# Graph neural network: four message-passing layers over gathered edge records

A Trainium2 kernel in raw Bass, and a series of changes to it. Each change is traced through the code, then its result is given.

A setup list, ordered by `s_set`, computes degrees, ranks and loop counts, and gpsimd then gathers two edge windows per tile of 128 nodes. For each tile the vector block turns the windows into records through `record`, the tensor block transposes the edge types into PSUM, the scalar block copies them into `typT`, and sync stores both to DRAM; tiles with more than `SUPER` edges per node loop over extra supers. Four layers then walk the records in blocks of `SLOTS`: sync loads a record, gpsimd gathers table rows into `kv[s]`, vector and scalar form the weights in the first three layers, and the tensor block sums the slots into `acc_ps`. Two slots alternate by parity, and semaphores compared with counts held in registers order the engines, while `run_chain` applies the dense steps per tile and `scatter_rows` writes the next table.

## The inputs

The reference program's inputs, by name, type and shape:

~~~text
x: float32 [3125, 256]
src: int32 [100000]
dst: int32 [100000]
edge_type_64: int32 [100000]
edge_weight: float32 [100000]
L0_gnn_query_emb: float32 [256]
L0_gnn_Wq: float32 [256, 256]
L0_gnn_bq: float32 [256]
L0_gnn_Wk: float32 [256, 256]
L0_gnn_bk: float32 [256]
L0_gnn_Wv: float32 [256, 256]
L0_gnn_bv: float32 [256]
L0_gnn_rel_w: float32 [64, 64]
L0_gnn_Wo: float32 [256, 256]
L0_gnn_bo: float32 [256]
L0_gnn_gamma: float32 [256]
L0_gnn_beta: float32 [256]
L1_gnn_Wq: float32 [256, 256]
L1_gnn_bq: float32 [256]
L1_gnn_Wk: float32 [256, 256]
L1_gnn_bk: float32 [256]
L1_gnn_Wv: float32 [256, 256]
L1_gnn_bv: float32 [256]
L1_gnn_Wp: float32 [256, 256]
L1_gnn_bp: float32 [256]
L1_gnn_ln_g: float32 [256]
L1_gnn_ln_b: float32 [256]
L1_gnn_W1: float32 [1024, 256]
L1_gnn_b1: float32 [1024]
L1_gnn_W2: float32 [256, 1024]
L1_gnn_b2: float32 [256]
L2_gnn_W: float32 [256, 256]
L2_gnn_att_src: float32 [4, 64]
L2_gnn_att_dst: float32 [4, 64]
L2_gnn_bias: float32 [256]
L3_gnn_W_l: float32 [256, 256]
L3_gnn_b_l: float32 [256]
L3_gnn_W_r: float32 [256, 256]
~~~

## The kernel

This version passes the check below. Parts that the changes do not touch are left out, as marked.

~~~python
from contextlib import ExitStack
import concourse.bass as bass
from concourse import mybir
F32, BF16 = mybir.dt.float32, mybir.dt.bfloat16
I32, U32 = mybir.dt.int32, mybir.dt.uint32
ALU = mybir.AluOpType
ACT = mybir.ActivationFunctionType
X = mybir.AxisListType.X
P = 128
SLOTS = 8
SUPER = 64
WIN = 32
SUB = SUPER // SLOTS
BIG = 1e30
EPS = 1e-5
ROW = 520
REC = 2 * SLOTS
def gnn_kernel(nc, io, out):
    n_nodes, d = io["x"].shape
    n_edges = io["pairs"].shape[0] // 2 - WIN
    nt = -(-n_nodes // P)
    n_pad = nt * P
# ... lines 23 to 35 left out
    with ctx:
        def sb(name, shape, dt=F32):
            return ctx.enter_context(nc.sbuf_tensor(name, shape, dt))
        def ps(name):
            return ctx.enter_context(nc.psum_tensor(name, [P, 512], F32))
        def sem(name):
            return ctx.enter_context(nc.semaphore(name))
        def dram(name, shape, dt=F32):
            return nc.dram_tensor(name, shape, dt).ap()
# ... lines 45 to 162 left out
        L = {i: {n: ([sem(f"l{i}_{n}{s}") for s in range(2)] if n in ("rec", "typ", "gat") else sem(f"l{i}_{n}"))
# ... lines 164 to 179 left out
        def turn(c, srcs):
            def pe(e):
                for n, s in enumerate(srcs):
                    for k in range(kc):
                        i = e.transpose(ps_b[c][:, (n * kc + k) * P:(n * kc + k + 1) * P],
                                        s[:, k * P:(k + 1) * P], ident[:, :])
                return i
            m = len(srcs) * kc
            return [
                ("tensor", pe),
                ("scalar", lambda e: e.copy(tT[c][:, 0:m, :].rearrange("p k n -> p (k n)"), ps_b[c][:, 0:m * P])),
            ]
        def product(e, dst, pairs, bias=None, plus=None):
            todo = list(pairs)
            if bias is not None:
                at, row = bias
                todo.append((ones[at:at + 1, :], row))
            if plus is not None:
                todo.append((ident[:, :], plus))
            for n, (a, b) in enumerate(todo):
                i = e.matmul(dst, a, b, start=(n == 0), stop=(n == len(todo) - 1))
            return i
        def heads_view(ap, layer):
            return ap.rearrange("p (h c) -> p h c", h=heads[layer])
# ... lines 204 to 219 left out
                def pe(e):
                    product(e, ps_a[c][:, 0:2 * d], [(lhs[k], w[:, k, 0:2 * d]) for k in range(kc)], (at, b[:, 0:2 * d]))
                    return product(e, ps_b[c][:, 0:d], [(lhs[k], w[:, k, 2 * d:3 * d]) for k in range(kc)],
                                   (at, b[:, 2 * d:3 * d]))
# ... lines 224 to 244 left out
        def message_steps(layer, c, acc, floor_op, floor):
            a = heads_view(acc, layer)
            n, m = heads[layer], hd[layer]
            r = rden[c][:, 0:n]
            return [
                ("vector", lambda e: e.tensor_scalar(r, a[:, :, m], floor, None, floor_op)),
                ("vector", lambda e: e.reciprocal(r, r)),
                ("vector", lambda e: e.tensor_tensor(heads_view(tmp[c][:, :], layer), a[:, :, 0:m],
                                                     r.unsqueeze(2).to_broadcast([P, n, m]), ALU.mult)),
            ]
        def post_steps(layer, t, c):
# ... lines 256 to 265 left out
            if layer == 1:
                def up(e):
                    for f in range(fc):
                        bank = (ps_a if f < fc // 2 else ps_b)[c]
                        i = product(e, bank[:, (f % (fc // 2)) * P:(f % (fc // 2) + 1) * P],
                                    [(wf1[:, k, f * P:(f + 1) * P], lhs[k]) for k in range(kc)])
                    return i
                def gelu(e):
                    for f in range(fc):
                        bank = (ps_a if f < fc // 2 else ps_b)[c]
                        i = e.activation(h1T[:, f, :], bank[:, (f % (fc // 2)) * P:(f % (fc // 2) + 1) * P],
                                         ACT.Gelu, bias=bf1[:, f:f + 1])
                    return i
                return (message_steps(1, c, acc_ps[t % 2][:, 0:vw[1]], ALU.max, 1e-30) + turn(c, [m])
                        + [("tensor", lambda e: product(e, a, [(lhs[k], wp[:, k, :]) for k in range(kc)], (64, bp), h)),
                           ("scalar", lambda e: e.copy(x1[:, :], a))]
                        + ln_steps(c, x1[:, :], m, ACT.Identity)
                        + [("vector", lambda e: e.tensor_tensor(m, m, ln_g[:, :], ALU.mult)),
# ... lines 284 to 289 left out
            if layer == 2:
                return (message_steps(2, c, acc_sb[c][:, :], ALU.add, 1e-16)
                        + [("vector", lambda e: e.tensor_tensor(m, m, bias2[:, :], ALU.add)),
                           ("vector", lambda e: e.scalar_tensor_tensor(x, m, 0.0, x, ALU.max, ALU.add))])
            return ([("scalar", lambda e: e.activation(m, acc_ps[t % 2][:, 0:d], ACT.Copy, scale=rdeg[:, t:t + 1]))]
                    + turn(c, [m, h])
                    + [("tensor", lambda e: product(e, a, [(lhs[k], wl[:, k, :]) for k in range(kc)]
# ... lines 297 to 323 left out
        def run_chain(me, e, layer, t):
            for n in range(len(chain[layer, t])):
                run_step(me, e, layer, t, n)
        def start_chain(me, e, t):
            tiles = [t - 1, t] if t % 2 else [t] if t == nt - 1 else []
            for n in range(max([len(chain[-1, u]) for u in tiles], default=0)):
                for u in tiles:
                    run_step(me, e, -1, u, n)
        degp, below, total = ps_s[:, 0:nt], ps_s[:, 32:32 + nt], ps_s[:, 64:64 + nt]
        def degree_products(e):
            e.matmul(below, lower[:, :], deg, start=True, stop=True)
            return e.matmul(total, ones[:, :], deg, start=True, stop=True)
        nh2 = heads[2]
        setup = [
# ... lines 338 to 349 left out
            ("row3", "vector", lambda e: e.memset(rows[:, :, 3], 0.0)),
            ("keyT", "tensor", lambda e: e.transpose(ps_s[0:nt, 128:256], key, ident[:, :])),
            ("key", "vector", lambda e: e.tensor_copy(keyT[0:nt, :], ps_s[0:nt, 128:256])),
            ("rank", "vector", lambda e: e.tensor_copy(rank_u, rank_f)),
            ("query", "vector", lambda e: e.tensor_scalar(query[:, :], query[:, :], 0.1, None, ALU.mult)),
# ... lines 355 to 363 left out
        setup += [
# ... lines 365 to 367 left out
            ("base1", "vector", lambda e: e.tensor_scalar(base_f[:, 1, :], info_sb[:, :, 1], float(WIN), float(n_edges - 1),
                                                          ALU.add, ALU.min)),
            ("base", "vector", lambda e: e.tensor_copy(base_u, base_f)),
            ("rdeg0", "vector", lambda e: e.tensor_scalar(rdeg[:, :], info_sb[:, :, 2], 1.0, None, ALU.max)),
            ("rdeg", "vector", lambda e: e.reciprocal(rdeg[:, :], rdeg[:, :])),
            ("degT", "tensor", lambda e: e.transpose(ps_s[0:nt, 256:384], info_sb[:, :, 2], ident[:, :])),
            ("max", "vector", lambda e: e.tensor_reduce(maxT[0:nt, :], ps_s[0:nt, 256:384], X, ALU.max)),
            ("maxT", "tensor", lambda e: e.transpose(ps_s[0:1, 384:384 + nt], maxT[0:nt, :], ident[0:nt, 0:nt])),
            ("cnt1", "vector", lambda e: e.tensor_scalar(cnt_f[0:1, 0:nt], ps_s[0:1, 384:384 + nt], 1.0, float(SLOTS - 1),
                                                         ALU.max, ALU.add)),
            ("cnt2", "vector", lambda e: e.tensor_scalar(cnt_f[0:1, nt:2 * nt], cnt_f[0:1, 0:nt], float(SUPER - SLOTS), None,
                                                         ALU.add)),
            ("cnt3", "vector", lambda e: e.tensor_copy(counts[:, :], cnt_f[0:1, :])),
            ("cnt4", "vector", lambda e: e.tensor_scalar(counts[0:1, 0:nt], counts[0:1, 0:nt], SLOTS.bit_length() - 1, None,
                                                         ALU.arith_shift_right)),
            ("counts", "vector", lambda e: e.tensor_scalar(counts[0:1, nt:2 * nt], counts[0:1, nt:2 * nt],
                                                           SUPER.bit_length() - 1, None, ALU.arith_shift_right)),
        ]
        SET = {name: n + 1 for n, (name, _, _) in enumerate(setup)}
        def run_setup(me, e, a, b):
            for n in range(SET[a] - 1, SET[b]):
                _, who, f = setup[n]
                if who == me:
                    if n:
                        e.wait_ge(s_set, n)
                    f(e).then_inc(s_set, 1)
        def scatter_rows(e, layer, t):
            c = t % 2
            e.wait_ge(s_ep[c], ep_end[layer - 1, t])
            src = x_all[:, t, :] if layer == 4 else h_all[:, t, :] if layer == 3 else stage[layer][c][:, :]
            dst = out if layer == 4 else table[layer]
            e.indirect_dma_start(
                out=dst, out_offset=bass.IndirectOffsetOnAxis(ap=order[:, t:t + 1], axis=0), in_=src, in_offset=None,
                bounds_check=n_nodes - 1, oob_is_err=False).then_inc(s_tab[layer][c], 16)
        def table_written(e, layer):
            for c in range(2):
                e.wait_ge(s_tab[layer][c], 16 * len(range(c, nt, 2)))
        class Counts:
            def __init__(self, e):
                self.e = e
                mk = e.alloc_register
                self.parity, self.block, self.next, self.next2 = mk("parity"), mk("block"), mk("next"), mk("next2")
                self.dma = [mk("dma0"), mk("dma1")]
                self.gathers = [mk("gat0"), mk("gat1")]
                self.n, self.n_super, self.rec, self.rec_tile = mk("n"), mk("n_super"), mk("rec"), mk("rec_tile")
            def layer(self):
                e = self.e
                e.reg_mov(self.parity, 0)
                e.reg_mov(self.block, 1)
                e.reg_mov(self.next, 2)
                e.reg_mov(self.next2, 3)
                e.reg_mov(self.rec, 0)
                e.reg_mov(self.rec_tile, 0)
                for s in range(2):
                    e.reg_mov(self.dma[s], 16)
                    e.reg_mov(self.gathers[s], 16 * SLOTS)
            def blocks(self, t, body):
                e = self.e
                e.reg_load(self.n, counts[0:1, t:t + 1])
                with e.Fori(0, self.n) as i:
                    with e.If(e.snap(self.parity) < 1):
                        body(0, i)
                        self.done(0)
                    with e.Else():
                        body(1, i)
                        self.done(1)
            def done(self, s):
                e = self.e
                e.reg_mov(self.parity, 1 - s)
                e.reg_add(self.block, self.block, 1)
                e.reg_add(self.next, self.next, 1)
                e.reg_add(self.next2, self.next2, 1)
                e.reg_add(self.dma[s], self.dma[s], 16)
                e.reg_add(self.gathers[s], self.gathers[s], 16 * SLOTS)
                e.reg_add(self.rec, self.rec, 1)
        def settle(e, register):
            e.reg_add(register, register, 0)
        online = (0, 2)
        blk = ctx.enter_context(nc.Block())
        @blk.sync
        def _(e):
            dst = io["dst"]
            e.wait_ge(s_con, 1)
            e.dma_start(dst_i[0:P - 1, 0:epp], dst[0:(P - 1) * epp].rearrange("(p j) -> p j", j=epp)).then_inc(s_lde, 16)
            e.dma_start(dst_i[P - 1:P, 0:n_last], dst[(P - 1) * epp:n_edges].rearrange("(p j) -> p j", p=1)).then_inc(s_lde, 16)
            pieces = 8
            for i in range(pieces):
                a, b = i * n_edges // pieces, (i + 1) * n_edges // pieces
                e.dma_start(windows[a:b, :], bass.AP(io["pairs"].tensor, 2 * a, [[2, b - a], [1, 2 * WIN]])).then_inc(s_win, 16)
            n = 0
            def load(dst_ap, src_ap):
                nonlocal n
                e.dma_start(dst_ap, src_ap).then_inc(s_ldw, 16)
                n += 1
            def chunks(ap):
                return ap.rearrange("(k p) n -> p k n", p=P)
# ... lines 464 to 484 left out
            for i in range(4):
                e.dma_start(table[i][zero_row:zero_row + 1, :], zeros[0:1, 0:width[i]]).then_inc(s_zero, 16)
            e.wait_ge(s_set, SET["key"])
            e.dma_start(key_row, keyT[0:nt, :]).then_inc(s_dma, 16)
            e.wait_ge(s_dma, 16)
            e.dma_start(key_bc, bass.AP(key_row.tensor, 0, [[0, P], [1, n_pad]])).then_inc(s_dma, 16)
            e.wait_ge(s_info, 16 * nt)
            e.dma_start(info_sb[:, :, :], info.rearrange("(t p) c -> p t c", p=P)).then_inc(s_dma, 16)
            at, extra = e.alloc_register("rec_at"), e.alloc_register("extra")
            n_super, x16 = e.alloc_register("prep_n"), e.alloc_register("x_dma")
            e.wait_ge(s_set, SET["counts"])
            e.reg_mov(at, 0)
            e.reg_mov(extra, 1)
            def store(i, s):
                a = e.snap(at, min_val=0, max_val=(max_supers - 1) * SUB)
                e.dma_start(rec[bass.ds(a, SUB), :, :].rearrange("b p c -> p b c"), recb[i].bitcast(U32)).then_inc(s, 16)
                e.dma_start(types[bass.ds(a * SLOTS, SUPER), :], typT[i][0:SUPER, :]).then_inc(s, 16)
                e.reg_add(at, at, SUB)
            for t in range(nt):
                e.wait_ge(s_pv, t + 1)
                e.wait_ge(s_pa, t + 1)
                store(t % 2, s_ps[t % 2])
                e.reg_load(n_super, counts[0:1, nt + t:nt + t + 1])
                with e.If(e.snap(n_super) > 1):
                    with e.Fori(1, n_super):
                        e.wait_ge(x_vec, extra)
                        e.wait_ge(x_act, extra)
                        store(2, x_st)
                        e.reg_add(extra, extra, 1)
            e.reg_add(x16, extra, 0)
            e.reg_alu(x16, x16, 32, ALU.mult)
            for s in range(2):
# ... lines 517 to 520 left out
            for layer in range(4):
# ... lines 522 to 526 left out
                for t in range(nt):
                    def body(s, i):
                        e.wait_ge(sm["idx"], ct.block)
                        a = e.snap(ct.rec, min_val=0, max_val=max_supers * SUB - 1)
                        e.dma_start(rec_sb[s][:, :], rec[bass.ds(a, 1), :, :].rearrange("a p c -> (a p) c")).then_inc(sm["rec"][s], 16)
                        if layer == 0:
                            e.wait_ge(sm["rel"], ct.block)
                            e.dma_start(ty_sb[s][:, :],
                                        types.rearrange("(b j) n -> b (j n)", j=SLOTS)[bass.ds(a, 1), :]
                                        .to_broadcast([n_rel, SLOTS * P])).then_inc(sm["typ"][s], 16)
                    ct.blocks(t, body)
                    e.reg_load(ct.n_super, counts[0:1, nt + t:nt + t + 1])
                    e.reg_alu(ct.n_super, ct.n_super, SUB, ALU.mult)
                    e.reg_add(ct.rec_tile, ct.rec_tile, ct.n_super)
                    e.reg_mov(ct.rec, ct.rec_tile)
        @blk.gpsimd
        def _(e):
            e.iota(iota_i, [[1, P]], base=0, channel_multiplier=0).then_inc(s_iota, 1)
            e.iota(node_i, [[P, nt]], base=0, channel_multiplier=1).then_inc(s_iota, 1)
            for ap, v in ((ident, 0.0), (ones, 1.0), (lower, 1.0)):
                e.memset(ap[:, :], v).then_inc(s_prep, 1)
            e.wait_ge(s_prep, 3)
            e.affine_select(out=ident[:, :], in_=ident[:, :], compare_op=ALU.not_equal, fill=1.0, base=0,
                            pattern=[[-1, P]], channel_multiplier=1).then_inc(s_prep, 1)
            e.affine_select(out=lower[:, :], in_=lower[:, :], compare_op=ALU.is_ge, fill=0.0, base=-1,
                            pattern=[[1, P]], channel_multiplier=-1).then_inc(s_prep, 1)
            e.wait_ge(s_set, SET["rank"])
            for t in range(nt):
                e.indirect_dma_start(out=info, out_offset=bass.IndirectOffsetOnAxis(ap=rank_u[:, t:t + 1], axis=0),
                                     in_=rows[:, t, :], in_offset=None).then_inc(s_info, 16)
            e.wait_ge(s_set, SET["order"])
            for t in range(nt):
                e.indirect_dma_start(out=x_all[:, t, :], out_offset=None, in_=io["x"],
                                     in_offset=bass.IndirectOffsetOnAxis(ap=order[:, t:t + 1], axis=0),
                                     bounds_check=n_nodes - 1, oob_is_err=False).then_inc(s_x, 16)
            e.wait_ge(s_set, SET["counts"])
            e.wait_ge(s_win, 16 * 8)
            n_super, extra = e.alloc_register("prep_n"), e.alloc_register("extra")
            e.reg_mov(extra, 1)
            def gather_windows(i, idx, s):
                for a in range(2):
                    e.indirect_dma_start(out=win[i][:, a * 2 * WIN:(a + 1) * 2 * WIN], out_offset=None, in_=windows,
                                         in_offset=bass.IndirectOffsetOnAxis(ap=idx[a], axis=0)).then_inc(s, 16)
            for t in range(nt):
                if t >= 3:
                    e.wait_ge(s_pv, t - 2)
                gather_windows(t % 3, [base_u[:, a, t:t + 1] for a in range(2)], s_wg[t % 3])
                e.reg_load(n_super, counts[0:1, nt + t:nt + t + 1])
                with e.If(e.snap(n_super) > 1):
                    with e.Fori(1, n_super):
                        e.wait_ge(x_idx, extra)
                        settle(e, extra)
                        gather_windows(3, [cur_u[:, a:a + 1] for a in range(2)], x_win)
                        e.reg_add(extra, extra, 1)
                if t >= 1:
                    scatter_rows(e, 0, t - 1)
            scatter_rows(e, 0, nt - 1)
            ct = Counts(e)
            e.wait_ge(s_zero, 64)
            e.wait_ge(s_rec, 1)
            for layer in range(4):
                sm = L[layer]
                table_written(e, layer)
                e.sem_inc(sm["open"], 1)
                e.sem_inc(sm["done"], 2)
                ct.layer()
                for t in range(nt):
                    def body(s, i):
                        e.wait_ge(sm["done"], ct.block)
                        e.wait_ge(sm["rec"][s], ct.dma[s])
                        settle(e, ct.block)
                        for j in range(SLOTS):
                            e.indirect_dma_start(out=kv[s][:, j, 0:width[layer]], out_offset=None, in_=table[layer],
                                                 in_offset=bass.IndirectOffsetOnAxis(ap=rec_sb[s][:, j:j + 1], axis=0)
                                                 ).then_inc(sm["gat"][s], 16)
                        if layer in online:
                            with e.If(i < 1):
                                e.indirect_dma_start(out=kv[s][:, SLOTS, 0:width[layer]], out_offset=None, in_=table[layer],
                                                     in_offset=bass.IndirectOffsetOnAxis(ap=order_c[:, t:t + 1], axis=0)
                                                     ).then_inc(sm["own"], 16)
                    ct.blocks(t, body)
                    if t >= 1:
                        scatter_rows(e, layer + 1, t - 1)
                scatter_rows(e, layer + 1, nt - 1)
            table_written(e, 4)
        @blk.vector
        def _(e):
            e.memset(dst_i, -1).then_inc(s_con, 1)
            e.memset(zeros[:, :], 0.0).then_inc(s_con, 1)
            e.memset(x_all[:, nt - 1, :], 0.0)
            for i in range(3):
                for c in range(2):
                    e.memset(stage[i][c][:, :], 1.0)
            e.memset(one_col[:, :], 1.0)
            e.wait_ge(s_iota, 2)
            e.tensor_copy(iota_rep, iota_i.unsqueeze(2).to_broadcast([P, P, hb])).then_inc(s_vv, 1)
            e.tensor_copy(iota_s[:, :], iota_i[:, 0:SUPER]).then_inc(s_vv, 1)
            e.tensor_copy(node_f, node_i).then_inc(s_vv, 1)
            e.wait_ge(s_vv, 3)
            e.tensor_copy(pidx[:, :], node_f[:, 0:1]).then_inc(s_vv, 1)
            e.tensor_scalar(neg_pidx[:, :], node_f[:, 0:1], -1.0, None, ALU.mult).then_inc(s_vv, 1)
            e.wait_ge(s_lde, 32)
            e.tensor_scalar(dst_hi, dst_i, 7, None, ALU.arith_shift_right).then_inc(s_vv, 1)
            e.wait_ge(s_vv, 6)
            e.tensor_copy(hi_bf, dst_hi).then_inc(s_vv, 1)
            e.tensor_scalar(dst_i, dst_i, P - 1, None, ALU.bitwise_and).then_inc(s_vv, 1)
# ... lines 633 to 651 left out
            e.wait_ge(s_dma, 48)
            run_setup("vector", e, "order", "counts")
            vv = [9 + nt]
            def record(w, r, remaining, last, own_wait):
                pairs = win[w].rearrange("p (n c) -> p n c", c=2)
                ops = [
                    lambda: e.tensor_copy(src_f, pairs[:, :, 0]),
                    lambda: e.tensor_copy(typ_f[r], pairs[:, :, 1]),
                    lambda: e.tensor_scalar(valid, iota_s[:, :], remaining, None, ALU.is_lt),
                    lambda: e.scalar_tensor_tensor(src_f, src_f, -float(zero_row), valid, ALU.add, ALU.mult),
                    lambda: e.tensor_scalar(recb[r][:, :, SLOTS:REC], valid.rearrange("p (b j) -> p b j", j=SLOTS),
                                            BIG, -BIG, ALU.mult, ALU.add),
                    lambda: e.tensor_scalar(recb[r].bitcast(U32)[:, :, 0:SLOTS], src_f.rearrange("p (b j) -> p b j", j=SLOTS),
                                            float(zero_row), None, ALU.add),
                ]
                for n, f in enumerate(ops):
                    if n == len(ops) - 1:
                        f().then_inc(last, 1)
                    else:
                        f().then_inc(own_wait[0], 1)
                        own_wait[1](n + 1)
            extra, x32, n_super = e.alloc_register("extra"), e.alloc_register("x32"), e.alloc_register("prep_n")
            xv = e.alloc_register("xv")
            e.reg_mov(extra, 1); e.reg_mov(x32, 32); e.reg_mov(xv, 0)
            e.sem_inc(x_st, 32)
            for t in range(nt):
                e.wait_ge(s_wg[t % 3], 32 * (t // 3 + 1))
                if t >= 2:
                    e.wait_ge(s_ps[t % 2], 32 * (t // 2))
                    e.wait_ge(s_pt, t - 1)
                if t:
                    e.wait_ge(s_pv, t)
                base = vv[0]
                record(t % 3, t % 2, info_sb[:, t, 2:3], s_pv, (s_vv, lambda n: e.wait_ge(s_vv, base + n)))
                vv[0] += 5
                e.reg_load(n_super, counts[0:1, nt + t:nt + t + 1])
                with e.If(e.snap(n_super) > 1):
                    def small(f):
                        f().then_inc(x_vv, 1)
                        e.reg_add(xv, xv, 1)
                        e.wait_ge(x_vv, xv)
                        settle(e, xv)
                    small(lambda: e.tensor_scalar(rem_f, info_sb[:, t, 2:3], 0.0, None, ALU.add))
                    for a in range(2):
                        small(lambda: e.tensor_scalar(cur_f[:, a:a + 1], info_sb[:, t, 1:2], float(a * WIN), None, ALU.add))
                    with e.Fori(1, n_super):
                        e.wait_ge(x_st, x32)
                        small(lambda: e.tensor_scalar(rem_f, rem_f, -float(SUPER), None, ALU.add))
                        small(lambda: e.tensor_scalar(cur_f, cur_f, float(SUPER), None, ALU.add))
                        e.tensor_scalar(cur_u, cur_f, float(n_edges - 1), None, ALU.min).then_inc(x_idx, 1)
                        e.wait_ge(x_win, x32)
                        def own(n):
                            e.reg_add(xv, xv, 1)
                            e.wait_ge(x_vv, xv)
                        record(3, 2, rem_f, x_vec, (x_vv, own))
                        e.wait_ge(x_vec, extra)
                        e.reg_add(x32, x32, 32)
                        e.reg_add(extra, extra, 1)
                start_chain("vector", e, t)
            ct = Counts(e)
            for layer in range(4):
                sm = L[layer]
                ct.layer()
                if layer == 3:
                    for t in range(nt):
                        run_chain("vector", e, layer, t)
                    continue
                nh = heads[layer]
# ... lines 720 to 724 left out
                S, D = score[:, :, 0:nh], shifted[:, :, 0:nh]
                M = newmax[:, 0:nh]
                def per_head(ap, last):
                    return ap.unsqueeze(3).to_broadcast([P, ap.shape[1], nh, last])
                for t in range(nt):
                    if layer in online:
                        e.wait_ge(sm["g"], ct.block)
                        if layer == 0:
                            e.memset(S[:, SLOTS, :], -BIG)
                        else:
                            e.tensor_copy(S[:, SLOTS, :], selfm_all[:, t, :])
                    def body(s, i):
                        B = ct.block
                        e.wait_ge(sm["gat"][s], ct.gathers[s])
                        K = kv[s][:, 0:SLOTS, 0:d].rearrange("p j (h c) -> p j h c", h=nh)
                        if layer == 0:
                            e.wait_ge(sm["rel"], ct.next2)
                            e.tensor_tensor(K, K, rel_ps[:, :].rearrange("p (j c) -> p j c", j=SLOTS).unsqueeze(2)
                                            .to_broadcast([P, SLOTS, nh, hid]), ALU.add).then_inc(sm["a"], 1)
                            e.wait_ge(sm["a"], ct.next)
                        S8 = S[:, 0:SLOTS, :]
                        if layer < 2:
                            flat = kv[s][:, 0:SLOTS, 0:d]
                            e.tensor_tensor(flat, flat, q_all[:, t:t + 1, :].to_broadcast([P, SLOTS, d]), ALU.mult).then_inc(sm["b"], 1)
                            e.wait_ge(sm["b"], B)
                            e.tensor_reduce(S8, K, X, ALU.add).then_inc(sm["c"], 1)
                            e.wait_ge(sm["c"], B)
                        if layer == 1:
                            e.tensor_scalar(S8, S8, float(hd[1]) ** -0.5, 10.0, ALU.mult, ALU.min).then_inc(sm["d"], 1)
                            e.wait_ge(sm["d"], B)
                            e.tensor_scalar(D[:, 0:SLOTS, :], S8, -10.0, None, ALU.max).then_inc(sm["f"], 1)
                            e.sem_inc(sm["idx"], 1)
                        else:
                            if layer == 2:
                                e.tensor_tensor(S8, kv[s][:, 0:SLOTS, vw[2]:vw[2] + nh],
                                                adst_all[:, t:t + 1, :].to_broadcast([P, SLOTS, nh]), ALU.add).then_inc(sm["b"], 1)
                                e.wait_ge(sm["b"], B)
                                e.scalar_tensor_tensor(S8, S8, 0.2, S8, ALU.mult, ALU.max).then_inc(sm["c"], 1)
                                e.wait_ge(sm["c"], B)
                            mask = rec_sb[s][:, SLOTS:REC].bitcast(F32).unsqueeze(2).to_broadcast([P, SLOTS, nh])
                            e.tensor_tensor(S8, S8, mask, ALU.add).then_inc(sm["idx"], 1)
                            e.wait_ge(sm["idx"], ct.next2)
                            e.tensor_reduce(M, S.rearrange("p j h -> p h j"), X, ALU.max).then_inc(sm["e"], 1)
                            e.wait_ge(sm["e"], B)
                            e.tensor_tensor(D, S, M.unsqueeze(1).to_broadcast([P, SLOTS + 1, nh]), ALU.subtract).then_inc(sm["f"], 1)
                            e.wait_ge(sm["f"], B)
                            e.tensor_copy(S[:, SLOTS, :], M).then_inc(sm["g"], 1)
                            e.wait_ge(sm["ev"], B)
                            settle(e, B)
                            with e.If(i < 1):
                                e.wait_ge(sm["own"], 16 * (t + 1))
                        e.wait_ge(sm["exp"], B)
                        n = SLOTS + (layer in online)
                        V = kv[s][:, 0:n, voff[layer]:voff[layer] + vw[layer]].rearrange("p j (h c) -> p j h c", h=nh)
                        e.tensor_tensor(V, V, per_head(weight[:, 0:n, 0:nh], hd[layer] + 1), ALU.mult).then_inc(sm["sum"], 1)
                    ct.blocks(t, body)
                    run_chain("vector", e, layer, t)
        def last_copy(e, sm, s, h, t, layer):
            e.copy(acc_sb[t % 2][:, 0:h], acc_ps[s][:, 0:h]).then_inc(sm["ev"], 1)
            e.copy(acc_sb[t % 2][:, h:vw[layer]], acc_ps[s][:, h:vw[layer]]).then_inc(sm["tile"], 1)
        @blk.scalar
        def _(e):
            extra, n_super = e.alloc_register("extra"), e.alloc_register("prep_n")
            e.reg_mov(extra, 1)
            e.wait_ge(s_set, SET["counts"])
            for t in range(nt):
                e.wait_ge(s_pt, t + 1)
                if t >= 2:
                    e.wait_ge(s_ps[t % 2], 32 * (t // 2))
                e.copy(typT[t % 2][0:SUPER, :], acc_ps[t % 2][0:SUPER, 0:P]).then_inc(s_pa, 1)
                e.reg_load(n_super, counts[0:1, nt + t:nt + t + 1])
                with e.If(e.snap(n_super) > 1):
                    with e.Fori(1, n_super):
                        e.wait_ge(x_pe, extra)
                        e.copy(typT[2][0:SUPER, :], ps_s[0:SUPER, 0:P]).then_inc(x_act, 1)
                        e.reg_add(extra, extra, 1)
                start_chain("scalar", e, t)
            ct = Counts(e)
            for layer in range(4):
                sm = L[layer]
                ct.layer()
                if layer == 3:
                    for t in range(nt):
                        run_chain("scalar", e, layer, t)
                    continue
                nh, n = heads[layer], SLOTS + (layer in online)
                if layer in online:
                    e.sem_inc(sm["ev"], 1)
                for t in range(nt):
                    def body(s, i):
                        if layer == 0:
                            e.wait_ge(sm["typ"][s], ct.dma[s])
                            e.wait_ge(sm["rel"], ct.next)
                            e.activation(onehot[:, :], ty_sb[s][:, :], ACT.Abs, bias=neg_pidx[0:n_rel, :]).then_inc(sm["abs"], 1)
                            e.wait_ge(sm["abs"], ct.block)
                            e.activation(onehot[:, :], onehot[:, :], ACT.Relu, bias=one_col[0:n_rel, :], scale=-1.0).then_inc(sm["hot"], 1)
                        if layer in online:
                            with e.If(i > 0):
                                e.wait_ge(sm["done"], ct.next)
                                e.copy(kv[s][:, SLOTS, voff[layer]:voff[layer] + vw[layer]],
                                       acc_ps[1 - s][:, 0:vw[layer]]).then_inc(sm["ev"], 1)
                        e.wait_ge(sm["f"], ct.block)
                        e.activation(weight[:, 0:n, 0:nh], shifted[:, 0:n, 0:nh], ACT.Exp,
                                     scale=float(hid) ** -0.5 if layer == 0 else 1.0).then_inc(sm["exp"], 1)
# ... lines 829 to 840 left out
        def _(e):
            e.wait_ge(s_prep, 5)
            for k in range(n_hist):
                e.wait_ge(s_hv, 2 * (k + 1))
                for c in range(hb):
                    i = e.matmul(degp, oh_lo[k % 2][:, :, c], oh_hi[k % 2][:, 0:nt, c],
                                 start=(k == 0 and c == 0), stop=(k == n_hist - 1 and c == hb - 1))
                i.then_inc(s_hp, 1)
            run_setup("tensor", e, "deg", "counts")
            extra, n_super = e.alloc_register("extra"), e.alloc_register("prep_n")
            e.reg_mov(extra, 1)
            e.wait_ge(s_set, SET["counts"])
            for t in range(nt):
                e.wait_ge(s_pv, t + 1)
                if t >= 2:
                    e.wait_ge(s_pa, t - 1)
                e.transpose(acc_ps[t % 2][0:SUPER, 0:P], typ_f[t % 2], ident[:, :]).then_inc(s_pt, 1)
                e.reg_load(n_super, counts[0:1, nt + t:nt + t + 1])
                with e.If(e.snap(n_super) > 1):
                    with e.Fori(1, n_super):
                        e.wait_ge(x_vec, extra)
                        settle(e, extra)
                        e.transpose(ps_s[0:SUPER, 0:P], typ_f[2], ident[:, :]).then_inc(x_pe, 1)
                        e.reg_add(extra, extra, 1)
                start_chain("tensor", e, t)
            ct = Counts(e)
            for layer in range(4):
                sm = L[layer]
                ct.layer()
                if layer == 0:
                    e.sem_inc(sm["rel"], 2)
                lo, hi = voff[layer], voff[layer] + sumw[layer]
                def add_up(s, bank, first, last):
                    n = SLOTS + (layer in online)
                    for j in range(n):
                        i = e.matmul(bank[:, 0:hi - lo], ident[:, :], kv[s][:, j, lo:hi], start=(first and j == 0),
                                     stop=(last and j == n - 1), skip_group_check=True)
                    i.then_inc(sm["done"], 1)
                for t in range(nt):
                    if layer not in online:
                        e.matmul(acc_ps[t % 2][:, 0:hi - lo], zeros[:, 0:P], zeros[:, 0:hi - lo], start=True, stop=False,
                                 skip_group_check=True)
                    def body(s, i):
                        if layer == 0:
                            e.wait_ge(sm["hot"], ct.block)
                            e.wait_ge(sm["a"], ct.block)
                            for j in range(SLOTS):
                                m = e.matmul(rel_ps[:, j * hid:(j + 1) * hid], onehot[:, j * P:(j + 1) * P], relw[:, :],
                                             start=True, stop=True)
                            m.then_inc(sm["rel"], 1)
                        if layer in online:
                            with e.If(i > 0):
                                e.wait_ge(sm["sum"], ct.block)
                                add_up(1 - s, acc_ps[1 - s], True, True)
                        elif layer == 1:
                            e.wait_ge(sm["sum"], ct.next)
                            add_up(s, acc_ps[t % 2], False, False)
                        else:
                            e.wait_ge(sm["gat"][s], ct.gathers[s])
                            e.sem_inc(sm["idx"], 1)
                            add_up(s, acc_ps[t % 2], False, False)
                    ct.blocks(t, body)
                    if layer in online:
                        e.wait_ge(sm["sum"], ct.block)
                        settle(e, ct.block)
                        with e.If(e.snap(ct.parity) < 1):
                            add_up(1, acc_ps[1], True, True)
                        with e.Else():
                            add_up(0, acc_ps[0], True, True)
                    else:
                        e.matmul(acc_ps[t % 2][:, 0:hi - lo], zeros[:, 0:P], zeros[:, 0:hi - lo], start=False, stop=True,
                                 skip_group_check=True).then_inc(sm["tile"], 1)
                    run_chain("tensor", e, layer, t)
N_LOADS = 12 + 6 + 1 + 4 + 6 + 2 + 2
def kernel(**inputs):
    import numpy as np
    import concourse.bacc as bacc
# ... lines 918 to 938 left out
    for name, v in arrays.items():
        v = np.ascontiguousarray(v)
        feed[f"in_{name}"] = v
        io[name] = nc.dram_tensor(f"in_{name}", v.shape, mybir.dt.from_np(v.dtype), kind="ExternalInput").ap()
    out = nc.dram_tensor("out_x", a["x"].shape, F32, kind="ExternalOutput").ap()
# ... lines 944 to 947 left out
~~~

## The check

Each version is built for the chip and then run in the instruction-level simulator with its race detector on. The run must end, and the outputs must be finite and agree with the reference within bounds. A version can fail by a data race (a PSUM bank conflict among them), a semaphore race, a deadlock, NaN or inf, wrong values, a read of memory that it has not written, or a refusal by the build. The simulator fills memory that was never written with NaN and refuses most reads of bytes that still belong to an earlier tile.

## Change 1, to the kernel above

~~~diff
--- before.py
+++ after.py
@@ -791,12 +791,12 @@
                 e.wait_ge(s_pt, t + 1)
                 if t >= 2:
                     e.wait_ge(s_ps[t % 2], 32 * (t // 2))
-                e.copy(typT[t % 2][0:SUPER, :], acc_ps[t % 2][0:SUPER, 0:P]).then_inc(s_pa, 1)
+                e.copy(typT[t % 2][0:SUPER, :], ps_s[0:SUPER, (t % 2) * P:(t % 2 + 1) * P]).then_inc(s_pa, 1)
                 e.reg_load(n_super, counts[0:1, nt + t:nt + t + 1])
                 with e.If(e.snap(n_super) > 1):
                     with e.Fori(1, n_super):
                         e.wait_ge(x_pe, extra)
-                        e.copy(typT[2][0:SUPER, :], ps_s[0:SUPER, 0:P]).then_inc(x_act, 1)
+                        e.copy(typT[2][0:SUPER, :], ps_s[0:SUPER, 2 * P:3 * P]).then_inc(x_act, 1)
                         e.reg_add(extra, extra, 1)
                 start_chain("scalar", e, t)
             ct = Counts(e)
~~~

The scalar block's copies into `typT` now read columns of `ps_s`: the parity-selected P columns in place of `acc_ps[t % 2]` for each tile, and columns 2P to 3P in place of 0 to P for extra supers. Two things are to be checked: whether the `ps_s` columns read after `s_pt` hold tile t's transposed types, and whether those read after `x_pe` hold the transpose of `typ_f[2]`.

`e.wait_ge(s_pt, t + 1)` releases the per-tile copy. The tensor block raises `s_pt` on `e.transpose(acc_ps[t % 2][0:SUPER, 0:P], typ_f[t % 2], ident[:, :])`, so the types are in `acc_ps[t % 2]`. At t = 0 the copy takes partitions 0–63, columns 0–127 of `ps_s`. The views `degp`, `below` and `total` lie there, strips of nt columns from 0, 32 and 64. Strips 32 apart mean nt is at most 32, so they end by column 96. The copy runs on through column 127, into PSUM that the transpose it waited for never filled.

`x_pe` is raised on `e.transpose(ps_s[0:SUPER, 0:P], typ_f[2], ident[:, :])`, columns 0–127. The copy into `typT[2]` takes columns 256–383, where `degT` wrote nt of the 64 partitions read. That is a second fault.

It needs `n_super` above 1 and stands behind tile 0's per-tile copy in the scalar block, so that first copy is the one met: it reads unwritten columns of `ps_s`.

Verdict: it reads memory that it has not written, or goes out of bounds.

Result: the version read memory that it had not written, or went out of bounds.

~~~text
RuntimeError: Attempt to read data for psum tensor ps_s (id: 8) accessed memory that's partially uninitialized
~~~

## Change 2, to the kernel above

~~~diff
--- before.py
+++ after.py
@@ -854,7 +854,7 @@
                 e.wait_ge(s_pv, t + 1)
                 if t >= 2:
                     e.wait_ge(s_pa, t - 1)
-                e.transpose(acc_ps[t % 2][0:SUPER, 0:P], typ_f[t % 2], ident[:, :]).then_inc(s_pt, 1)
+                e.transpose(ps_s[0:SUPER, (t % 2) * P:(t % 2 + 1) * P], typ_f[t % 2], ident[:, :]).then_inc(s_pt, 1)
                 e.reg_load(n_super, counts[0:1, nt + t:nt + t + 1])
                 with e.If(e.snap(n_super) > 1):
                     with e.Fori(1, n_super):
~~~

The tensor block's per-tile transpose of `typ_f[t % 2]` now writes parity-selected columns of `ps_s` in place of `acc_ps[t % 2]`. Two things are to be checked: whether the extra-super transposes into `ps_s[0:SUPER, 0:P]` and the per-tile transposes never disturb each other's unread data, and whether the location the scalar block copies into `typT[t % 2]` after `s_pt` holds that tile's transpose.

`ps` allocates `[P, 512]` F32, 2,048 bytes per partition, so every column of `ps_s` shares one bank. Even tiles and extra supers now write columns 0–127, odd tiles 128–255, and the scalar block reads columns 0–127 after `x_pe`. After an even tile t before the last, `start_chain` has no tiles. Tile t+1's transpose then waits for `s_pv` at t+2 and at most `s_pa` at t, and neither counts `x_act`. If tile t has extra supers, that write is unordered with their last copy in the bank, a fault.

The per-tile copy is still `e.copy(typT[t % 2][0:SUPER, :], acc_ps[t % 2][0:SUPER, 0:P])`, while `s_pt` now counts transposes into `ps_s`. The tensor block's `add_up` and zero matmuls into `acc_ps` come in the layer loop, behind the whole tile loop. That loop passes t = 2 only with `s_pa` at 1, which is tile 0's copy itself.

So tile 0's copy reads `acc_ps[0]` before those writes. It precedes every extra copy in the scalar block and is met first: a read of unwritten PSUM.

Verdict: it reads memory that it has not written, or goes out of bounds.

Result: the version read memory that it had not written, or went out of bounds.

~~~text
RuntimeError: Attempt to read data for psum tensor acc_ps0 (id: 1) accessed memory that's uninitialized
~~~

## Change 3, to the kernel above

~~~diff
--- before.py
+++ after.py
@@ -791,12 +791,12 @@
                 e.wait_ge(s_pt, t + 1)
                 if t >= 2:
                     e.wait_ge(s_ps[t % 2], 32 * (t // 2))
-                e.copy(typT[t % 2][0:SUPER, :], acc_ps[t % 2][0:SUPER, 0:P]).then_inc(s_pa, 1)
+                e.copy(typT[t % 2][0:SUPER, :], ps_s[0:SUPER, (t % 2) * P:(t % 2 + 1) * P]).then_inc(s_pa, 1)
                 e.reg_load(n_super, counts[0:1, nt + t:nt + t + 1])
                 with e.If(e.snap(n_super) > 1):
                     with e.Fori(1, n_super):
                         e.wait_ge(x_pe, extra)
-                        e.copy(typT[2][0:SUPER, :], ps_s[0:SUPER, 0:P]).then_inc(x_act, 1)
+                        e.copy(typT[2][0:SUPER, :], ps_s[0:SUPER, 2 * P:3 * P]).then_inc(x_act, 1)
                         e.reg_add(extra, extra, 1)
                 start_chain("scalar", e, t)
             ct = Counts(e)
@@ -854,7 +854,7 @@
                 e.wait_ge(s_pv, t + 1)
                 if t >= 2:
                     e.wait_ge(s_pa, t - 1)
-                e.transpose(acc_ps[t % 2][0:SUPER, 0:P], typ_f[t % 2], ident[:, :]).then_inc(s_pt, 1)
+                e.transpose(ps_s[0:SUPER, (t % 2) * P:(t % 2 + 1) * P], typ_f[t % 2], ident[:, :]).then_inc(s_pt, 1)
                 e.reg_load(n_super, counts[0:1, nt + t:nt + t + 1])
                 with e.If(e.snap(n_super) > 1):
                     with e.Fori(1, n_super):
~~~

The per-tile type transpose and its copy into `typT[t % 2]` move to parity-selected columns of `ps_s`, and the extra-super copy into `typT[2]` reads columns 2P to 3P. Two things are to be checked: whether the columns copied after `x_pe` are those the transpose of `typ_f[2]` wrote, and whether each per-tile transpose in `ps_s` stays intact until its `s_pa` copy.

`x_pe` is raised by the transpose into `ps_s[0:SUPER, 0:P]`, columns 0–127. The copy into `typT[2]` reads columns 256–383, which `degT` wrote on partitions 0 to nt - 1. An extra super therefore never gets its own types, a fault wherever `n_super` exceeds 1.

Tile 0 uses columns 0–127 and tile 1 columns 128–255, both on partitions 0–63. `ps` gives `[P, 512]` F32, 2,048 bytes per partition, so both halves are one bank. The Trainium skill's PSUM page says two engines on one bank and quadrant collide even on disjoint columns. At t = 1, `if t >= 2` skips the `s_pa` wait, leaving `s_pv` at 2. The vector block reaches that after waiting on `s_wg[1]` and `s_pv`, neither of which follows the scalar copy. Tile 1's transpose can write while tile 0's copy reads.

This needs no extra super. Were there one in tile 0, its transpose, behind `x_vec` alone, would already clash with tile 0's copy before `x_pe` released the wrong read. The bank conflict is met first, and a chip suffers it too.

Verdict: it fails with a data race.

Result: the version failed with a data race.

~~~text
PsumBankConflict: PSUM bank conflict (core 0): PE WRITE(ps_s) and the earlier Activation READ(ps_s) both use PSUM bank 7, partitions 0-31, and nothing orders them: the earlier instruction is Activation instruction #1 and engine PE is only synchronized with Activation instructions through #0. Two engines may not access one 2048-byte PSUM bank within the same 32-partition quadrant at the same time, reads included and whether or not their bytes overlap (here partitions 0-63 on Activation and 0-63 on PE): the bank is one single-ported RAM per partition and the hardware does not arbitrate. On trn2 the NEFF runs to completion and NRT reports TRAINIUM_NC_ERROR_TYPE_PSUM_COLLISION (NRT_EXEC_COMPLETED_WITH_ERR, code 1004), a colliding read can return corrupted data and a colliding Activation or DVE write is mostly dropped; measured for every pairing of a PE write, an Activation read or write and a DVE read or write in one block, clean across quadrants and across banks. Order the two with a semaphore wait, or put them on different banks. (neuron-cc's scheduler fences such pairs, in a pass concourse does not run; Tile serializes the accesses to each PSUM bank.)
[cut]
~~~

## Change 4, to the kernel above

This one passes the check and is taken as given; later changes start from it.

~~~diff
--- before.py
+++ after.py
@@ -704,7 +704,6 @@
                             e.reg_add(xv, xv, 1)
                             e.wait_ge(x_vv, xv)
                         record(3, 2, rem_f, x_vec, (x_vv, own))
-                        e.wait_ge(x_vec, extra)
                         e.reg_add(x32, x32, 32)
                         e.reg_add(extra, extra, 1)
                 start_chain("vector", e, t)
@@ -770,7 +769,6 @@
                             e.wait_ge(sm["f"], B)
                             e.tensor_copy(S[:, SLOTS, :], M).then_inc(sm["g"], 1)
                             e.wait_ge(sm["ev"], B)
-                            settle(e, B)
                             with e.If(i < 1):
                                 e.wait_ge(sm["own"], 16 * (t + 1))
                         e.wait_ge(sm["exp"], B)
~~~

## Change 5, on top of change 4

~~~diff
--- before.py
+++ after.py
@@ -440,8 +440,6 @@
                 e.reg_add(self.dma[s], self.dma[s], 16)
                 e.reg_add(self.gathers[s], self.gathers[s], 16 * SLOTS)
                 e.reg_add(self.rec, self.rec, 1)
-        def settle(e, register):
-            e.reg_add(register, register, 0)
         online = (0, 2)
         blk = ctx.enter_context(nc.Block())
         @blk.sync
@@ -559,7 +557,7 @@
                 e.indirect_dma_start(out=x_all[:, t, :], out_offset=None, in_=io["x"],
                                      in_offset=bass.IndirectOffsetOnAxis(ap=order[:, t:t + 1], axis=0),
                                      bounds_check=n_nodes - 1, oob_is_err=False).then_inc(s_x, 16)
-            e.wait_ge(s_set, SET["counts"])
+            e.wait_ge(s_set, SET["base"])
             e.wait_ge(s_win, 16 * 8)
             n_super, extra = e.alloc_register("prep_n"), e.alloc_register("extra")
             e.reg_mov(extra, 1)
@@ -575,7 +573,6 @@
                 with e.If(e.snap(n_super) > 1):
                     with e.Fori(1, n_super):
                         e.wait_ge(x_idx, extra)
-                        settle(e, extra)
                         gather_windows(3, [cur_u[:, a:a + 1] for a in range(2)], x_win)
                         e.reg_add(extra, extra, 1)
                 if t >= 1:
@@ -594,7 +591,6 @@
                     def body(s, i):
                         e.wait_ge(sm["done"], ct.block)
                         e.wait_ge(sm["rec"][s], ct.dma[s])
-                        settle(e, ct.block)
                         for j in range(SLOTS):
                             e.indirect_dma_start(out=kv[s][:, j, 0:width[layer]], out_offset=None, in_=table[layer],
                                                  in_offset=bass.IndirectOffsetOnAxis(ap=rec_sb[s][:, j:j + 1], axis=0)
@@ -617,6 +613,7 @@
             for i in range(3):
                 for c in range(2):
                     e.memset(stage[i][c][:, :], 1.0)
+            e.memset(acc_sb[0][:, :], 0.0)
             e.memset(one_col[:, :], 1.0)
             e.wait_ge(s_iota, 2)
             e.tensor_copy(iota_rep, iota_i.unsqueeze(2).to_broadcast([P, P, hb])).then_inc(s_vv, 1)
@@ -679,8 +676,6 @@
                 if t >= 2:
                     e.wait_ge(s_ps[t % 2], 32 * (t // 2))
                     e.wait_ge(s_pt, t - 1)
-                if t:
-                    e.wait_ge(s_pv, t)
                 base = vv[0]
                 record(t % 3, t % 2, info_sb[:, t, 2:3], s_pv, (s_vv, lambda n: e.wait_ge(s_vv, base + n)))
                 vv[0] += 5
@@ -690,7 +685,6 @@
                         f().then_inc(x_vv, 1)
                         e.reg_add(xv, xv, 1)
                         e.wait_ge(x_vv, xv)
-                        settle(e, xv)
                     small(lambda: e.tensor_scalar(rem_f, info_sb[:, t, 2:3], 0.0, None, ALU.add))
                     for a in range(2):
                         small(lambda: e.tensor_scalar(cur_f[:, a:a + 1], info_sb[:, t, 1:2], float(a * WIN), None, ALU.add))
@@ -789,12 +783,12 @@
                 e.wait_ge(s_pt, t + 1)
                 if t >= 2:
                     e.wait_ge(s_ps[t % 2], 32 * (t // 2))
-                e.copy(typT[t % 2][0:SUPER, :], acc_ps[t % 2][0:SUPER, 0:P]).then_inc(s_pa, 1)
+                e.copy(typT[t % 2][0:SUPER, :], ps_s[0:SUPER, (t % 2) * P:(t % 2 + 1) * P]).then_inc(s_pa, 1)
                 e.reg_load(n_super, counts[0:1, nt + t:nt + t + 1])
                 with e.If(e.snap(n_super) > 1):
                     with e.Fori(1, n_super):
                         e.wait_ge(x_pe, extra)
-                        e.copy(typT[2][0:SUPER, :], ps_s[0:SUPER, 0:P]).then_inc(x_act, 1)
+                        e.copy(typT[2][0:SUPER, :], ps_s[0:SUPER, 2 * P:3 * P]).then_inc(x_act, 1)
                         e.reg_add(extra, extra, 1)
                 start_chain("scalar", e, t)
             ct = Counts(e)
@@ -852,13 +846,12 @@
                 e.wait_ge(s_pv, t + 1)
                 if t >= 2:
                     e.wait_ge(s_pa, t - 1)
-                e.transpose(acc_ps[t % 2][0:SUPER, 0:P], typ_f[t % 2], ident[:, :]).then_inc(s_pt, 1)
+                e.transpose(ps_s[0:SUPER, (t % 2) * P:(t % 2 + 1) * P], typ_f[t % 2], ident[:, :]).then_inc(s_pt, 1)
                 e.reg_load(n_super, counts[0:1, nt + t:nt + t + 1])
                 with e.If(e.snap(n_super) > 1):
                     with e.Fori(1, n_super):
                         e.wait_ge(x_vec, extra)
-                        settle(e, extra)
-                        e.transpose(ps_s[0:SUPER, 0:P], typ_f[2], ident[:, :]).then_inc(x_pe, 1)
+                        e.transpose(ps_s[0:SUPER, 2 * P:3 * P], typ_f[2], ident[:, :]).then_inc(x_pe, 1)
                         e.reg_add(extra, extra, 1)
                 start_chain("tensor", e, t)
             ct = Counts(e)
@@ -900,7 +893,6 @@
                     ct.blocks(t, body)
                     if layer in online:
                         e.wait_ge(sm["sum"], ct.block)
-                        settle(e, ct.block)
                         with e.If(e.snap(ct.parity) < 1):
                             add_up(1, acc_ps[1], True, True)
                         with e.Else():
~~~

The change removes `settle` and the vector wait on `s_pv`, clears `acc_sb[0]`, moves type transposes and copies to separate `ps_s` columns, and starts gpsimd window gathers at `SET["base"]`. Two things are to be checked: whether each `record` writes `src_f` only after its predecessor's last read, and whether `counts` is written before gpsimd's `reg_load` of `n_super`.

In `record`, the first five operations are each waited for through `s_vv`. The sixth reads `src_f` and raises only `s_pv`. The version it starts from had `e.wait_ge(s_pv, t)` ahead of the next record. Now tile 1 opens with `e.tensor_copy(src_f, pairs[:, :, 0])` behind `s_wg[1]` alone, so that overwrite is unordered against tile 0's last read, a fault.

Each setup step adds one to `s_set`. After `base` come `rdeg0`, `rdeg`, `degT`, `max`, `maxT`, `cnt1`, `cnt2`, then `cnt3`, which writes `counts` eight steps later; the shift of columns nt to 2nt is step ten. gpsimd passes at `SET["base"]`, waits for `s_win`, issues tile 0's two gathers without waiting for them, and runs `e.reg_load(n_super, counts[0:1, nt + t:nt + t + 1])`. No wait places that load after `cnt3`.

The load is met first. Tile 1's record needs `s_wg[1]`, whose gathers gpsimd issues after this load. Tile 1's transpose, which also shares the `ps_s` bank with tile 0's unordered copy, needs that record. The read of `counts` races with its write.

Verdict: it fails with a data race.

Result: the version failed with a data race.

~~~text
RaceCondition: Single-core race (core 0)
READ(counts) without proper synchronization with prior op WRITE(counts) which is DVE instruction #271, but this READ is only synchronized with DVE instructions through #265.
Prior Instruction I-17069 : DVE TensorCopy wait:S[s_set]>=33 out=[dt.int32@counts_set:[[50, 1], [1, 50]]] in=[dt.float32@kv1_set+3010:[[4680, 1], [1, 50]]]  update:S[s_set]++1
Current Instruction I-6661 :  PL TensorLoad out=[R[Pool_prep_n]] in=[dt.int32@counts_set+25:[[50, 1], [1, 1]]] 
~~~
